# A change to a kernel

A Trainium2 kernel in Tile for eight cores. Each change is traced through the code before it is run; then its result is given, and at the end why.

## The inputs

From the reference program:

~~~python
kernel_name = 'mk_vit_tower_postln_d1_tok_img768_r4_138674'
~~~

The reference program's inputs, by name, type and shape, before any split over the cores:

~~~text
x: bfloat16 [8, 3, 512, 192]
L0_tok_freq_bands: bfloat16 [6]
L0_tok_W: bfloat16 [192, 6912]
L0_attn_w_qkv: bfloat16 [576, 192]
L0_attn_b_qkv: bfloat16 [576]
L0_attn_w_proj: bfloat16 [192, 192]
L0_attn_b_proj: bfloat16 [192]
L0_ffn_gate_w: bfloat16 [8, 192]
L0_ffn_w13: bfloat16 [8, 1024, 192]
L0_ffn_w2: bfloat16 [8, 192, 512]
L0_ffn_norm_w: bfloat16 [8, 192]
~~~

## The kernel

This version passes the check below.

~~~python
from contextlib import nullcontext
import numpy as np
import concourse.bass as bass
from concourse import mybir
from concourse.kernels.custom_comms.mesh import tile_mesh_allgather_device
dt = mybir.dt
A = mybir.AluOpType
AF = mybir.ActivationFunctionType
AX = mybir.AxisListType
ET = mybir.EngineType
BF, F16, F32, I32 = dt.bfloat16, dt.float16, dt.float32, dt.int32
R8 = ("core_a", "core_b", "hbm")
ALL = [list(range(8))]
CAP = 1280.0
SLOTS = 64
SINSCALE = 6.2831845 / 65536.0
def input_shard_spec():
    return {
        "x": (R8, None, None, None),
        "L0_tok_W": (R8, None),
        "L0_ffn_w13": (R8, None, None),
        "L0_ffn_w2": (R8, None, None),
        "L0_ffn_norm_w": (R8, None),
    }
def kernel(tc, ins, outs):
    nc = tc.nc
    V, S, G, T, Y = nc.vector, nc.scalar, nc.gpsimd, nc.tensor, nc.sync
    out = outs[0]
    with tc.sbuf_pool(name="cst", bufs=1) as cst, tc.sbuf_pool(name="wk", bufs=2) as wk, \
            tc.psum_pool(name="big", bufs=2) as pbig, tc.psum_pool(name="sm", bufs=4) as psm:
        def C(shape, d, name):
            return cst.tile(shape, d, name=name)
        def W(shape, d, name, bufs=2):
            return wk.tile(shape, d, name=name, bufs=bufs)
        def SM(shape, d):
            return psm.tile(shape, d, name="sm")
        def BIG(shape=(128, 2, 512), d=F32):
            return pbig.tile(list(shape), d, name="big")
        x_s = W([128, 4, 576], BF, "wsag", 1)
        xv = ins["x"][:, :, :, :].flatten().rearrange("(p t c) -> p t c", t=4, p=128)
        fqb = C([128, 6], BF, "fqb")
        w_s = C([96, 1536], BF, "w_s")
        w_r = C([24, 768], BF, "w_r")
        for j in range(4):
            (Y if j % 2 == 0 else S).dma_start(out=w_s[24 * j:24 * j + 24, :], in_=ins["L0_tok_W"][:, 1536 * j:1536 * j + 1536])
        S.dma_start(out=w_r[:], in_=ins["L0_tok_W"][:, 6144:6912])
        Y.dma_start(out=x_s[:, 0:2, :], in_=xv[:, 0:2, :])
        S.dma_start(out=fqb[:], in_=ins["L0_tok_freq_bands"][:].partition_broadcast(128))
        Y.dma_start(out=x_s[:, 2:4, :], in_=xv[:, 2:4, :])
        wq_s = C([96, 6, 192], BF, "wq_s")
        Y.dma_start(out=wq_s[:], in_=ins["L0_attn_w_qkv"][:, :].rearrange("(j p) c -> p j c", p=96))
        wp_s = C([96, 2, 192], BF, "wp_s")
        Y.dma_start(out=wp_s[:], in_=ins["L0_attn_w_proj"][:, :].rearrange("(j p) c -> p j c", p=96))
        idf = C([128, 128], F32, "idf")
        G.memset(idf[:], 0.0)
        G.affine_select(out=idf[:], in_=idf[:], compare_op=A.not_equal, fill=1.0, base=0, pattern=[[-1, 128]], channel_multiplier=1)
        idb = C([128, 128], BF, "idb")
        G.tensor_copy(idb[:], idf[:])
        off = C([128, 1], F32, "off")
        G.memset(off[0:64, :], 0.0)
        G.memset(off[64:128, :], 16384.0)
        qwa = C([128, 36, 32], BF, "qwa")
        qwb = C([65, 36, 32], BF, "qwb")
        hTa = C([128, 512], F16, "hTa")
        hTb = C([65, 512], F16, "hTb")
        oTa = C([128, 512], F16, "oTa")
        oTb = C([65, 512], F16, "oTb")
        fq = C([128, 6], F32, "fq")
        xT = C([128, 5, 512], BF, "xT")
        wv = w_s[:].rearrange("o (d k) -> o k d", k=12)
        wr = w_r[:].rearrange("o (d k) -> o k d", k=12)
        qkT = C([128, 3, 3, 512], F16, "qkT")
        em = C([128, 2], F32, "em")
        for k in range(2):
            G.memset(em[:, k:k + 1], 0.0)
            for m in range(2):
                p0 = 64 * m + 32 * k
                G.memset(em[p0:p0 + 32, k:k + 1], 1.0)
        Vt = C([128, 4, 12, 32], F16, "Vt")
        h32 = C([128, 4, 192], F32, "h32")
        wpa = C([128, 192], BF, "wpa")
        wpb = C([65, 192], BF, "wpb")
        PCS = [[0], [1, 2], [3, 4, 5]]
        mine = [C([128, 216 * len(p)], BF, f"wmine{k}") for k, p in enumerate(PCS)]
        ev = [C([128, 8, 216 * len(p)], BF, f"WT{k}") for k, p in enumerate(PCS)]
        WT = [e[:].rearrange("p r (j o) -> p r j o", o=24) for e in ev]
        WI = {i: (k, q) for k, p in enumerate(PCS) for q, i in enumerate(p)}
        dum = C([1, 1], F32, "dum")
        G.memset(dum[:], 0.0)
        deferred = []
        def x_transposes(hf):
            hs = slice(256 * hf, 256 * hf + 256)
            pa = BIG([128, 4, 256], BF)
            pb = SM([128, 256], BF)
            for tt in range(2):
                t = 2 * hf + tt
                c = slice(128 * tt, 128 * tt + 128)
                for d in range(4):
                    T.transpose(pa[:, d, c], x_s[:, t, 128 * d:128 * d + 128], idb[:])
                for s in range(2):
                    T.transpose(pb[64 * s:64 * s + 64, c], x_s[:, t, 512:576], idb[:])
            if hf == 0:
                S.copy(xT[:, 0:2, hs], pa[:, 0:2, :])
                V.tensor_copy(xT[:, 2:4, hs], pa[:, 2:4, :])
                V.tensor_copy(xT[:, 4, hs], pb[:])
            else:
                deferred.append(lambda: (V.tensor_copy(xT[:, 0:4, hs], pa[:]), V.tensor_copy(xT[:, 4, hs], pb[:])))
        def w_piece(pc):
            ps = SM([128, 9 * len(PCS[pc]), 24], BF)
            for q, i in enumerate(PCS[pc]):
                for s in range(2):
                    T.transpose(ps[:, 9 * q + 4 * s:9 * q + 4 * s + 4, :].rearrange("p j o -> p (j o)"), wv[:, 6 * s + i, :], idb[0:96, 0:96])
            for q, i in enumerate(PCS[pc]):
                for s in range(2):
                    T.transpose(ps[64 * s:64 * s + 64, 9 * q + 8, :], wr[:, 6 * s + i, :], idb[0:24, 0:24])
            if pc == 2:
                return lambda: V.tensor_copy(mine[pc][:], ps[:].rearrange("p j o -> p (j o)"))
            S.copy(mine[pc][:], ps[:].rearrange("p j o -> p (j o)"))
        def phase(hf, i, pool):
            hs = slice(256 * hf, 256 * hf + 256)
            ph = W([128, 9, 256], I32, "ph", 3)
            V.tensor_scalar(ph[:, 0:4, :], xT[:, 0:4, hs], fq[:, i:i + 1], None, A.mult)
            if not pool:
                V.tensor_scalar(ph[:, 4:8, :], xT[:, 0:4, hs], fq[:, i:i + 1], 16384.0, A.mult, A.add)
                V.tensor_scalar(ph[:, 8, :], xT[:, 4, hs], fq[:, i:i + 1], off[:, 0:1], A.mult, A.add)
            else:
                V.tensor_scalar(ph[:, 4:6, :], xT[:, 0:2, hs], fq[:, i:i + 1], 16384.0, A.mult, A.add)
                G.tensor_scalar(ph[:, 6:8, :], xT[:, 2:4, hs], fq[:, i:i + 1], 16384.0, A.mult, A.add)
                G.tensor_scalar(ph[:, 8, :], xT[:, 4, hs], fq[:, i:i + 1], off[:, 0:1], A.mult, A.add)
            return ph
        sins = []
        def sin(c, ph):
            ft = W([128, 9, 256], F16, "ft", 4)
            lo = ph[:].rearrange("p a b -> p (a b)").bitcast(dt.int16).rearrange("p (a b t) -> p a b t", t=2, b=256)[:, :, :, 0]
            if c == 0:
                parts = [(slice(0, 4), slice(0, 256)), (slice(4, 9), slice(0, 256))]
            elif c == 11:
                parts = [(slice(0, 9), slice(0, 128)), (slice(0, 9), slice(128, 256))]
            else:
                parts = [(slice(0, 9), slice(0, 256))]
            for a, b in parts:
                sins.append(S.activation(ft[:, a, b], lo[:, a, b], AF.Sin, scale=SINSCALE).ins)
            return ft
        def tok_mm(acc, i, ft, tts=(0, 1)):
            for tt in tts:
                for j in range(9):
                    T.matmul(acc[:, tt, :], lhsT=ft[:, j, 128 * tt:128 * tt + 128], rhs=WT[WI[i][0]][:, :, 9 * WI[i][1] + j, :],
                             start=(i == 0 and j == 0 and tt == 0), stop=(i == 5 and j == 8), skip_group_check=True)
        h16s = {}
        def h_evac(hf, acc, tts=(0, 1)):
            if hf not in h16s:
                h16s[hf] = W([128, 2, 192], F16, "h16")
            h16 = h16s[hf]
            for tt in tts:
                V.tensor_copy(h16[:, tt, :], acc[:, tt, :])
            return h16
        def h_tr(hf, h16):
            hs = slice(256 * hf, 256 * hf + 256)
            ph = SM([128, 2, 256], F16)
            for tt in range(2):
                T.transpose(ph[:, 0, 128 * tt:128 * tt + 128], h16[:, tt, 0:128], idh[:])
            for tt in range(2):
                T.transpose(ph[0:64, 1, 128 * tt:128 * tt + 128], h16[:, tt, 128:192], idh[:])
            return lambda: (V.tensor_copy(hTa[:, hs], ph[:, 0, :]), V.tensor_copy(hTb[0:64, hs], ph[0:64, 1, :]))
        def qk_mm(ps, w, qd, hs):
            hsl = slice(12 * w + 4 * qd, 12 * w + 4 * qd + 4)
            T.matmul(ps, lhsT=qwa[:, hsl, :].rearrange("p a b -> p (a b)"), rhs=hTa[:, hs], start=True, stop=False)
            T.matmul(ps, lhsT=qwb[:, hsl, :].rearrange("p a b -> p (a b)"), rhs=hTb[:, hs], start=False, stop=True)
        def qkv_qk(hf, w, q0, q1):
            hs = slice(256 * hf, 256 * hf + 256)
            ps = SM([128, q1 - q0, 256], F32)
            for qd in range(q0, q1):
                qk_mm(ps[:, qd - q0, :], w, qd, hs)
            def evac():
                if w:
                    V.tensor_copy(qkT[:, 2, q0:q1, hs], ps[:])
                else:
                    for k in range(2):
                        V.tensor_scalar(qkT[:, k, q0:q1, hs], ps[:], em[:, k:k + 1], None, A.mult)
            return evac
        def qkv_v(hf, acc):
            for tt in range(2):
                t = 2 * hf + tt
                ts = slice(128 * t, 128 * t + 128)
                ps = SM([128, 12, 17], F32)
                T.matmul(ps[:], lhsT=hTa[:, ts], rhs=qwa[:, 24:36, 0:17], start=True, stop=False)
                T.matmul(ps[:], lhsT=hTb[:, ts], rhs=qwb[:, 24:36, 0:17], start=False, stop=True)
                V.tensor_copy(Vt[:, t, :, 0:17], ps[:])
            V.tensor_copy(h32[:, 2 * hf:2 * hf + 2, :], acc[:])
        def prep_attn():
            pa = SM([128, 36, 16], BF)
            pb = SM([64, 36, 16], BF)
            for j in range(6):
                T.transpose(pa[:, 6 * j:6 * j + 6, :].rearrange("p a b -> p (a b)"), wq_s[:, j, 0:128], idb[0:96, 0:96])
                T.transpose(pb[:, 6 * j:6 * j + 6, :].rearrange("p a b -> p (a b)"), wq_s[:, j, 128:192], idb[0:96, 0:96])
            return lambda: (V.tensor_copy(qwa[:, :, 0:16], pa[:]), V.tensor_copy(qwb[0:64, :, 0:16], pb[:]))
        def prep_proj():
            pa = SM([128, 192], BF)
            pb = SM([64, 192], BF)
            for j in range(2):
                T.transpose(pa[:, 96 * j:96 * j + 96], wp_s[:, j, 0:128], idb[0:96, 0:96])
                T.transpose(pb[:, 96 * j:96 * j + 96], wp_s[:, j, 128:192], idb[0:96, 0:96])
            return lambda: (V.tensor_copy(wpa[:], pa[:]), V.tensor_copy(wpb[0:64, :], pb[:]))
        exps = []
        main = [True]
        groups = [(a, kp, hp) for a in range(2) for kp in range(2) for hp in range(6)]
        Sq, Pq, O = [], [], []
        def attn_s(a, kp, hp):
            qs = slice(256 * a, 256 * a + 256)
            Sx = BIG([128, 2, 2, 256])
            qd, k = hp // 2, hp % 2
            for kk in range(2):
                kt = 2 * kp + kk
                for j in range(2):
                    p0 = 64 * j
                    T.matmul(Sx[:, j, kk, :], lhsT=qkT[p0:p0 + 64, 2, qd, 128 * kt:128 * kt + 128],
                             rhs=qkT[p0:p0 + 64, k, qd, qs], start=True, stop=True, tile_position=(p0, 0))
            return Sx
        def attn_e(Sx):
            P = W([128, 2, 2, 256], BF, "P", 8)
            with tc.issue_after(sins[-1]) if main[0] else nullcontext():
                exps.append(S.activation(P[:].rearrange("p a b c -> p (a b c)"), Sx[:].rearrange("p a b c -> p (a b c)"), AF.Exp, scale=0.25).ins)
            return P
        def new_o():
            return SM([128, 2, 256], F32), SM([128, 256], F32)
        def attn_pv(g):
            a, kp, hp = groups[g]
            qd = hp // 2
            for kk in range(2):
                kt = 2 * kp + kk
                for j in range(4):
                    o = O[a][0][32 * j:32 * j + 32, qd, :] if qd < 2 else O[a][1][32 * j:32 * j + 32, :]
                    T.matmul(o, lhsT=Vt[:, kt, 4 * qd + j, :], rhs=Pq[g + j % 2][:, j // 2, kk, :],
                             start=(kp == 0 and kk == 0 and qd != 1), stop=(kp == 1 and kk == 1), skip_group_check=True, tile_position=(0, 32 * j))
        chunks = [(hf, i) for hf in range(2) for i in range(6)]
        idh = C([128, 128], F16, "idh")
        g_s = C([8, 192], BF, "g_s")
        w13_s = W([128, 8, 192], BF, "wy", 1)
        w2_s = C([96, 2, 512], BF, "w2_s")
        bp_s = C([96, 2], BF, "bp_s")
        nwa = C([128, 1], BF, "nwa")
        nwb = C([128, 1], BF, "nwb")
        ltm = C([128, 8, 8], F32, "ltm")
        ones = C([128, 128], BF, "ones")
        ut = C([128, 128], BF, "ut")
        uti = C([128, 128], BF, "uti")
        iota = C([128, SLOTS], BF, "iota")
        msk = C([128, 4, 10], BF, "msk")
        nhalf = C([128, 4], F32, "nhalf")
        G.memset(nhalf[:], -0.5)
        def small_loads():
            Y.dma_start(out=qwb[64:65, :, 0:16], in_=ins["L0_attn_b_qkv"][:].rearrange("(a h d) -> a h d", a=1, d=16))
            Y.dma_start(out=wpb[64:65, :], in_=ins["L0_attn_b_proj"][:].unsqueeze(0))
            nwv = ins["L0_ffn_norm_w"][:, :].flatten().unsqueeze(1)
            Y.dma_start(out=g_s[:], in_=ins["L0_ffn_gate_w"][:, :])
            Y.dma_start(out=bp_s[:], in_=ins["L0_attn_b_proj"][:].rearrange("(j p) -> p j", p=96))
            Y.dma_start(out=nwa[:], in_=nwv[0:128, :])
            for k in range(2):
                Y.dma_start(out=nwb[64 * k:64 * k + 64, :], in_=nwv[128:192, :])
        def late_loads(after):
            lds = [Y.dma_start(out=w13_s[:], in_=ins["L0_ffn_w13"][:, :, :].flatten().rearrange("(m p c) -> p m c", m=8, p=128)),
                   Y.dma_start(out=w2_s[:], in_=ins["L0_ffn_w2"][:, :, :].flatten().rearrange("(j p h) -> p j h", p=96, h=512))]
            for ld in lds:
                tc.add_manual_dep(ld.ins, after.name, mybir.DependencyInfo(mybir.DependencyClass.Sync, mybir.DependencyReason.DATA), reason="after the W exchange")
            pid = Y.partition_id()
            tab = np.zeros((8, 8, 8), np.float32)
            for r in range(8):
                tab[r, :r, :] = 1.0
            ltab = nc.inline_tensor(tab.reshape(8, 64))
            Y.dma_start(out=ltm[:].rearrange("p r e -> p (r e)"), in_=ltab[bass.ds(pid, 1), :].partition_broadcast(128).rearrange("p a f -> p (a f)"))
        def late_consts():
            G.memset(ones[:], 1.0)
            G.memset(ut[:], 1.0)
            G.affine_select(out=ut[:], in_=ut[:], compare_op=A.is_gt, fill=0.0, base=0, pattern=[[1, 128]], channel_multiplier=-1)
            G.memset(uti[:], 1.0)
            G.affine_select(out=uti[:], in_=uti[:], compare_op=A.is_ge, fill=0.0, base=0, pattern=[[1, 128]], channel_multiplier=-1)
            G.iota(iota[:], pattern=[[1, SLOTS]], base=1, channel_multiplier=0, allow_small_or_imprecise_dtypes=True)
        EW1 = C([128, 8, 1536], F16, "EW1")
        EW2 = C([128, 8, 768], F16, "EW2")
        def prep_gate():
            gm = C([8, 1], F32, "gm")
            gc = C([8, 192], F32, "gc")
            gr = C([8, 192], F32, "gr")
            gs3 = C([8, 3, 192], BF, "gs3")
            wpx = C([96, 2, 193], BF, "wpx")
            G.tensor_copy(wpx[:, :, 0:192], wp_s[:])
            G.tensor_copy(wpx[:, :, 192], bp_s[:])
            V.tensor_reduce(gm[:], g_s[:], AX.X, A.add)
            V.tensor_scalar(gm[:], gm[:], 1.0 / 192.0, None, A.mult)
            V.tensor_scalar(gc[:], g_s[:], gm[:, 0:1], None, A.subtract)
            yield
            V.tensor_copy(gs3[:, 0, :], gc[:])
            V.tensor_tensor(gr[:], gc[:], gs3[:, 0, :], A.subtract)
            V.tensor_copy(gs3[:, 1, :], gr[:])
            V.tensor_tensor(gs3[:, 2, :], gr[:], gs3[:, 1, :], A.subtract)
            yield
            pg = SM([128, 2, 8], F32)
            T.transpose(pg[:, 0, :], gc[:, 0:128], idf[0:8, 0:8])
            T.transpose(pg[0:64, 1, :], gc[:, 128:192], idf[0:8, 0:8])
            pj = SM([96, 2, 3, 8], BF)
            for j in range(2):
                for k in range(3):
                    T.transpose(pj[:, j, k, :], gs3[:, k, 96 * j:96 * j + 96], idb[0:8, 0:8])
            yield
            gj = C([96, 2, 24], BF, "gj")
            V.tensor_copy(gj[:], pj[:].rearrange("p j k e -> p j (k e)"))
            V.tensor_copy(gha[:, 0:8], pg[:, 0, :])
            V.tensor_copy(ghb[0:64, 0:8], pg[0:64, 1, :])
            V.tensor_tensor(gha[:, 8:16], pg[:, 0, :], gha[:, 0:8], A.subtract)
            V.tensor_tensor(ghb[0:64, 8:16], pg[0:64, 1, :], ghb[0:64, 0:8], A.subtract)
            yield
            pw = SM([128, 2, 24], F32)
            for j in range(2):
                T.matmul(pw[:, 0, :], lhsT=wpx[:, j, 0:128], rhs=gj[:, j, :], start=(j == 0), stop=(j == 1), skip_group_check=True)
            for j in range(2):
                T.matmul(pw[0:65, 1, :], lhsT=wpx[:, j, 128:193], rhs=gj[:, j, :], start=False, stop=(j == 1), skip_group_check=True)
            yield
            wsum = C([128, 2, 8], F32, "wsum")
            V.tensor_reduce(wsum[:, 0, :], pw[:, 0, :].rearrange("p (k e) -> p e k", e=8), AX.X, A.add)
            V.tensor_reduce(wsum[0:65, 1, :], pw[0:65, 1, :].rearrange("p (k e) -> p e k", e=8), AX.X, A.add)
            V.tensor_copy(wga[:, 0:8], wsum[:, 0, :])
            V.tensor_copy(wgb[:, 0:8], wsum[0:65, 1, :])
            V.tensor_tensor(wga[:, 8:16], wsum[:, 0, :], wga[:, 0:8], A.subtract)
            V.tensor_tensor(wgb[:, 8:16], wsum[0:65, 1, :], wgb[:, 0:8], A.subtract)
        def prep_ffn():
            me = W([128, 2304], F16, "ft", 4)
            ps = SM([128, 8, 128], BF)
            for m in range(8):
                T.transpose(ps[:, m, :], w13_s[:, m, 0:128], idb[:])
            yield
            V.tensor_scalar(me[:, 0:1024], ps[:].rearrange("p a b -> p (a b)"), nwa[:, 0:1], None, A.mult)
            yield
            ps = SM([128, 4, 128], BF)
            for m in range(8):
                p0 = 64 * (m // 4)
                T.transpose(ps[p0:p0 + 64, m % 4, :], w13_s[:, m, 128:192], idb[:])
            yield
            V.tensor_scalar(me[:, 1024:1536], ps[:].rearrange("p a b -> p (a b)"), nwb[:, 0:1], None, A.mult)
            yield
            ps = SM([128, 4, 192], BF)
            for k in range(4):
                for j in range(2):
                    T.transpose(ps[:, k, 96 * j:96 * j + 96], w2_s[:, j, 128 * k:128 * k + 128], idb[0:96, 0:96])
            yield
            V.tensor_copy(me[:, 1536:2304], ps[:].rearrange("p a b -> p (a b)"))
            with tc.collective(replica_groups=ALL, shared_outs=[EW1[:], EW2[:]], sems=2) as cc:
                i1 = cc.remote_dma_broadcast_einops(EW1[:], me[:, 0:1536], remote_sem=cc.sems[0], repeat="R p f -> S p R f")
                i2 = cc.remote_dma_broadcast_einops(EW2[:], me[:, 1536:2304], remote_sem=cc.sems[1], repeat="R p f -> S p R f")
                cc.wait_inc(cc.sems[0], i1, acquire=[EW1[:]])
                cc.wait_inc(cc.sems[1], i2, acquire=[EW2[:]])
        def v_bound():
            V.tensor_reduce(vb[:, 0:1], Vt[:, :, :, 0:16], AX.XYZ, A.max, apply_absolute_value=True)
            V.tensor_scalar(vb[:, 0:1], vb[:, 0:1], 16.0, None, A.is_lt)
        wga = C([128, 16], F16, "wga")
        wgb = C([65, 16], F16, "wgb")
        gha = C([128, 16], F16, "gha")
        ghb = C([65, 16], F16, "ghb")
        vb = C([128, 2], F32, "vb")
        def rsqrt(v, n, name):
            y = W([128, n], F32, name + "_y")
            G.tensor_tensor(y[:], v, nhalf[:, 0:n], A.pow)
            return y
        x1 = C([128, 4, 192], F32, "x1")
        wgt = C([128, 4, 8], F32, "wgt")
        z = C([128, 4, 256], F16, "z")
        zg = W([128, 2, 2, 8, 2 * SLOTS], F16, "ph", 3)
        Pm = W([128, 2, 8, 2 * SLOTS], F16, "ft", 4)
        def post_half(a):
            qs = slice(256 * a, 256 * a + 256)
            tl = slice(2 * a, 2 * a + 2)
            o16 = W([128, 2, 12, 16], F16, "o16")
            rec = W([128, 2, 12], F32, "rec")
            zs = W([128, 2, 12], F32, "zsum")
            oU = W([128, 3, 256], F16, "oU")
            def evac_o(dst, src):
                if a:
                    S.activation(dst, src, AF.Copy, scale=0.0625)
                else:
                    V.tensor_scalar(dst, src, 0.0625, None, A.mult)
            evac_o(oU[:, 0:2, :], O[a][0][:])
            yield
            pt = SM([128, 2, 12, 32], F16)
            def norm_tr(q0, q1):
                for qt in range(2):
                    for qd in range(q0, q1):
                        T.transpose(pt[:, qt, 4 * qd:4 * qd + 4, :].rearrange("p h d -> p (h d)"), oU[:, qd, 128 * qt:128 * qt + 128], idh[:])
            def norm(q0, q1):
                hh = slice(4 * q0, 4 * q1)
                V.tensor_copy(zs[:, :, hh], pt[:, :, hh, 16])
                V.reciprocal(rec[:, :, hh], zs[:, :, hh])
                V.tensor_tensor(o16[:, :, hh, :], pt[:, :, hh, 0:16], rec[:, :, hh].unsqueeze(3).to_broadcast([128, 2, 4 * (q1 - q0), 16]), A.mult)
            norm_tr(0, 2)
            yield
            norm(0, 2)
            evac_o(oU[:, 2, :], O[a][1][:])
            yield
            norm_tr(2, 3)
            yield
            norm(2, 3)
            yield
            po = SM([128, 2, 256], F16)
            ov = o16[:].rearrange("p t h d -> p t (h d)")
            for qt in range(2):
                T.transpose(po[:, 0, 128 * qt:128 * qt + 128], ov[:, qt, 0:128], idh[:])
            for qt in range(2):
                T.transpose(po[0:64, 1, 128 * qt:128 * qt + 128], ov[:, qt, 128:192], idh[:])
            yield
            V.tensor_copy(oTa[:, qs], po[:, 0, :])
            V.tensor_copy(oTb[0:64, qs], po[0:64, 1, :])
            yield
            yv = W([128, 2, 192], F32, "yv")
            st = W([128, 2, 6], F32, "st")
            mv = W([128, 2, 2], F32, "mv")
            lr = W([128, 2, 8], F32, "lr")
            m8 = W([128, 2, 8], F32, "m8")
            ps = SM([128, 2, 256], F32)
            for qt in range(2):
                ts = slice(256 * a + 128 * qt, 256 * a + 128 * qt + 128)
                terms = [(oTa, wga, 16), (oTb, wgb, 16), (hTa, gha, 16), (hTb, ghb, 16)]
                for k, (l, r, n) in enumerate(terms):
                    T.matmul(ps[:, qt, 192:192 + n], lhsT=l[:, ts], rhs=r[0:l.shape[0], 0:n], start=(qt == 0 and k == 0), stop=(k == 3), skip_group_check=True)
            for qt in range(2):
                ts = slice(256 * a + 128 * qt, 256 * a + 128 * qt + 128)
                T.matmul(ps[:, qt, 0:192], lhsT=oTa[:, ts], rhs=wpa[:], start=False, stop=False, skip_group_check=True)
                T.matmul(ps[:, qt, 0:192], lhsT=oTb[:, ts], rhs=wpb[:], start=False, stop=True, skip_group_check=True)
            yield
            V.tensor_reduce(lr[:], ps[:, :, 192:208].rearrange("p q (s e) -> p q e s", e=8), AX.X, A.add)
            for qt in range(2):
                V.max(out=m8[:, qt, :], in_=lr[:, qt, :])
            V.tensor_tensor(msk[:, tl, 0:8], lr[:], m8[:, :, 1:2].to_broadcast([128, 2, 8]), A.is_ge)
            V.tensor_tensor(yv[:], ps[:, :, 0:192], h32[:, tl, :], A.add)
            yield
            pq = SM([128, 2, 8], F32)
            T.matmul(pq[:], lhsT=uti[:], rhs=msk[:, tl, 0:8], start=True, stop=True)
            yield
            for qt in range(2):
                V.bn_stats(st[:, qt, :], yv[:, qt, :])
            for qt in range(2):
                V.bn_aggr(mv[:, qt, :], st[:, qt, :])
            sl = W([128, 2, 8], BF, "sl")
            V.tensor_tensor(sl[:], pq[:], msk[:, tl, 0:8], A.mult)
            ve = W([128, 2, 2], F32, "ve")
            V.tensor_scalar(ve[:, 0, :], mv[:, :, 1], 1e-5, None, A.add)
            V.tensor_scalar(ve[:, 1, :], mv[:, :, 1], 1.0 + 0.25e-6, 0.25e-11, A.mult, A.add)
            rs = rsqrt(ve[:].rearrange("p a b -> p (a b)"), 4, "r1")
            yield
            for qt in range(2):
                t = 2 * a + qt
                V.tensor_tensor(Pm[:, a, :, SLOTS * qt:SLOTS * qt + SLOTS], iota[:].unsqueeze(1).to_broadcast([128, 8, SLOTS]), sl[:, qt, :].unsqueeze(2).to_broadcast([128, 8, SLOTS]), A.is_equal)
                V.tensor_scalar(z[:, t, 0:192], yv[:, qt, :], mv[:, qt, 0:1], rs[:, 2 + qt:3 + qt], A.subtract, A.mult)
                V.tensor_copy(z[:, t, 192:256], z[:, t, 128:192])
                G.tensor_scalar(x1[:, t, :], yv[:, qt, :], mv[:, qt, 0:1], rs[:, qt:qt + 1], A.subtract, A.mult)
                if qt == 0:
                    yield
            bz = W([128, 4], F32, "bz")
            V.tensor_reduce(bz[:, 0:1], zs[:].rearrange("p a h -> p (a h)"), AX.X, A.max)
            V.tensor_reduce(bz[:, 1:2], zs[:].rearrange("p a h -> p (a h)"), AX.X, A.min)
            V.tensor_reduce(bz[:, 2:3], sl[:].rearrange("p a e -> p (a e)"), AX.X, A.max)
            V.tensor_scalar(bz[:, 0:1], bz[:, 0:1], 3750.0, None, A.is_lt)
            V.tensor_scalar(bz[:, 1:2], bz[:, 1:2], 0.0625, None, A.is_gt)
            V.tensor_scalar(msk[:, 2 * a, 9:10], bz[:, 2:3], float(SLOTS) + 0.5, None, A.is_lt)
            V.tensor_tensor(bz[:, 0:1], bz[:, 0:1], bz[:, 1:2], A.mult)
            V.tensor_tensor(msk[:, 2 * a, 8:9], bz[:, 0:1], vb[:, 0:1], A.mult)
            yield
            for qt in range(2):
                t = 2 * a + qt
                pgs = []
                for k in range(2):
                    pg = SM([128, 8, SLOTS], F32)
                    T.matmul(pg[:], lhsT=z[:, t, 128 * k:128 * k + 128], rhs=Pm[:, a, :, SLOTS * qt:SLOTS * qt + SLOTS], start=True, stop=True)
                    pgs.append(pg)
                yield
                if a:
                    S.copy(zg[:, a, 0, :, SLOTS * qt:SLOTS * qt + SLOTS], pgs[0][:])
                else:
                    V.tensor_copy(zg[:, a, 0, :, SLOTS * qt:SLOTS * qt + SLOTS], pgs[0][:])
                S.copy(zg[:, a, 1, :, SLOTS * qt:SLOTS * qt + SLOTS], pgs[1][:])
                yield
            mid = W([128, 2], F32, "mid")
            V.tensor_tensor(mid[:], m8[:, :, 0], m8[:, :, 1], A.add)
            dl = W([128, 2, 8], F32, "dl")
            V.scalar_tensor_tensor(dl[:], mid[:].unsqueeze(2).to_broadcast([128, 2, 8]), -0.5, lr[:], A.mult, A.add)
            for qt in range(2):
                S.activation(dl[:, qt, :], dl[:, qt, :], AF.Tanh, scale=rs[:, qt:qt + 1])
            V.scalar_tensor_tensor(wgt[:, tl, :], dl[:], 1.0, msk[:, tl, 0:8], A.add, A.mult)
        cw = C([128, 4, 8], F32, "cw")
        pos = C([128, 4, 8], F32, "pos")
        bs = C([128, 8, 8], F32, "bs")
        base = C([128, 8], F32, "base")
        cwb = C([128, 4, 8], F16, "cwb")
        cnt = C([128, 10], F32, "cnt")
        fl = C([1, 2], F32, "fl")
        fli = C([1, 2], I32, "fli")
        sc1 = C([128, 4], F32, "sc1")
        allc = C([128, 8, 10], F32, "allc")
        Pw = W([128, 2, 8, 2 * SLOTS], F16, "ft", 4)
        def counts():
            pc = SM([128, 10], F32)
            for t in range(4):
                T.matmul(pc[:], lhsT=ones[:], rhs=msk[:, t, :], start=(t == 0), stop=(t == 3))
            V.tensor_copy(cnt[:], pc[:])
            tile_mesh_allgather_device(tc, allc[:], cnt[:], "R p f -> S p R f", replica_groups=ALL)
        def route():
            pp = SM([128, 8], F32)
            for t in range(4):
                T.matmul(pp[:], lhsT=ut[:], rhs=msk[:, t, 0:8], start=(t == 0), stop=(t == 3))
            V.tensor_copy(pos[:, 0, :], pp[:])
            for t in range(3):
                V.tensor_tensor(pos[:, t + 1, :], pos[:, t, :], msk[:, t, 0:8], A.add)
            yield
            if main[0]:
                V.tensor_reduce(fl[:], allc[0:1, :, 8:10].rearrange("p r e -> p e r"), AX.X, A.min)
                V.tensor_copy(fli[:], fl[:])
            V.tensor_tensor(bs[:], allc[:, :, 0:8], ltm[:], A.mult)
            V.tensor_reduce(base[:], bs[:].rearrange("p r e -> p e r"), AX.X, A.add)
            V.tensor_scalar(base[:], base[:], -1.0, CAP, A.mult, A.add)
            yield
            V.tensor_tensor(pos[:], pos[:], base[:].unsqueeze(1).to_broadcast([128, 4, 8]), A.is_lt)
            V.scalar_tensor_tensor(cw[:], pos[:], 0.5, wgt[:], A.mult, A.mult)
            V.tensor_reduce(sc1[:], cw[:], AX.X, A.add)
            V.tensor_scalar(sc1[:], sc1[:], 1.0, None, A.add)
            V.tensor_copy(cwb[:], cw[:])
            for t in range(4):
                if t % 2 == 0:
                    yield
                c = slice(SLOTS * (t % 2), SLOTS * (t % 2) + SLOTS)
                G.tensor_tensor(Pw[:, t // 2, :, c], Pm[:, t // 2, :, c], cwb[:, t, :].unsqueeze(2).to_broadcast([128, 8, SLOTS]), A.mult)
        ys = W([128, 2, 8, 192], F16, "wsag", 1)
        GU, HID = {}, {}
        def moe_up(a, e):
            wa = EW1[:, e, 0:1024].rearrange("p (m h) -> p m h", h=128)
            wb = EW1[:, e, 1024:1536].rearrange("p (m h) -> p m h", h=128)
            gu = BIG([128, 2, 4, 128])
            for j in range(4):
                for w in range(2):
                    T.matmul(gu[:, w, j, :], lhsT=wa[:, 4 * w + j, :], rhs=zg[:, a, 0, e, :], start=(j == 0), stop=False, skip_group_check=True)
            for j in range(4):
                for w in range(2):
                    T.matmul(gu[:, w, j, :], lhsT=wb[64 * w:64 * w + 64, j, :], rhs=zg[64 * w:64 * w + 64, a, 1, e, :], start=False, stop=True, skip_group_check=True)
            sg = W([128, 4, 128], F16, "sg", 3)
            S.activation(sg[:], gu[:, 0], AF.Silu)
            hid = W([128, 4, 128], F16, "hid", 3)
            V.tensor_tensor(hid[:], gu[:, 1], sg[:], A.mult)
            HID[a, e] = hid
        def moe_down(a, e):
            w2 = EW2[:, e, :].rearrange("p (k d) -> p k d", d=192)
            py = SM([128, 192], F32)
            for k in range(4):
                T.matmul(py[:], lhsT=HID[a, e][:, k, :], rhs=w2[:, k, :], start=(k == 0), stop=(k == 3))
            S.copy(ys[:, a, e, :], py[:])
        yo = W([128, 4, 192], F32, "wy", 1)
        PTs = {}
        def scat_prep(a):
            pt = SM([128, 8, 128], F16)
            for e in range(8):
                T.transpose(pt[:, e, :], Pw[:, a, e, :], idh[:])
            PTs[a] = W([128, 8, 128], F16, "PT")
            S.copy(PTs[a][:], pt[:])
        def final(a, dense=False):
            acc = [] if dense else [SM([128, 192], F32), SM([128, 192], F32)]
            for e in range(0 if dense else 8):
                if e == 7:
                    yield
                for tt in range(2):
                    T.matmul(acc[tt][:], lhsT=PTs[a][64 * tt:64 * tt + 64, e, :], rhs=ys[64 * tt:64 * tt + 64, a, e, :],
                             start=(e == 0), stop=(e == 7), skip_group_check=True)
            yield
            st = W([128, 2, 6], F32, "fst")
            mv = W([128, 2, 2], F32, "fmv")
            for tt in range(2):
                t = 2 * a + tt
                if not dense:
                    V.scalar_tensor_tensor(yo[:, t, :], x1[:, t, :], sc1[:, t:t + 1], acc[tt][:], A.mult, A.add)
            for tt in range(2):
                t = 2 * a + tt
                V.bn_stats(st[:, tt, :], yo[:, t, :])
            for tt in range(2):
                V.bn_aggr(mv[:, tt, :], st[:, tt, :])
            yield
            ve = W([128, 2], F32, "fve")
            V.tensor_scalar(ve[:], mv[:, :, 1], 1e-5, None, A.add)
            rs = rsqrt(ve[:], 2, "rf")
            ob = W([128, 384], BF, "ob")
            for tt in range(2):
                t = 2 * a + tt
                V.tensor_scalar(ob[:, 192 * tt:192 * tt + 192], yo[:, t, :], mv[:, tt, 0:1], rs[:, tt:tt + 1], A.subtract, A.mult)
            ag = W([128, 8, 384], BF, "ph", 3)
            tile_mesh_allgather_device(tc, ag[:], ob[:], "R p f -> S p R f", replica_groups=ALL)
            ov = out[:, :, :].rearrange("r (p t) c -> p r (t c)", t=4)
            Y.dma_start(out=ov[:, :, 384 * a:384 * a + 384], in_=ag[:])
        def run(gen, n=1):
            for _ in range(n):
                next(gen, None)
        with tc.manual_schedule(engines={ET.PE, ET.DVE, ET.Activation, ET.Pool}):
            S.activation(dum[:], dum[:], AF.Sin)
            V.memset(hTa[:], 0.0)
            pw0 = BIG()
            for k in range(7):
                T.matmul(pw0[:, k % 2, :], lhsT=hTa[:, 0:128], rhs=hTa[:], start=True, stop=True)
            G.tensor_copy(idh[:], idf[:])
            V.memset(qwa[:], 0.0)
            V.memset(qwb[:], 0.0)
            V.memset(qwb[64:65, 12:24, 16:17], 64.0)
            V.memset(qwb[64:65, 24:36, 16:17], 1.0)
            V.memset(hTb[64:65, :], 1.0)
            V.memset(oTb[64:65, :], 1.0)
            V.memset(Vt[:], 0.0)
            V.memset(msk[:], 0.0)
            V.memset(ghb[64:65, :], 0.0)
            V.tensor_scalar(fq[:], fqb[:], 65536.0, None, A.mult)
            w_piece(0)
            x_transposes(0)
            w_piece(1)
            wp2 = w_piece(2)
            phs = {0: phase(0, 0, False)}
            x_transposes(1)
            fts = {0: sin(0, phs[0])}
            phs[1] = phase(*chunks[1], False)
            wp2()
            accs = [SM([128, 2, 192], F32), SM([128, 2, 192], F32)]
            dl_ = {}
            pgt = prep_gate()
            def tok_step(c):
                hf, i = chunks[c]
                if c + 1 < 12:
                    fts[c + 1] = sin(c + 1, phs[c + 1])
                if c + 2 < 12:
                    phs[c + 2] = phase(*chunks[c + 2], c + 2 >= 5)
                if c == 0:
                    small_loads()
                if c == 1:
                    deferred.pop()()
                if c == 2:
                    dl_["pw"]()
                if c in (3, 4):
                    run(pgt)
                if c == 4:
                    late_loads(sins[6])
                if c == 5:
                    dl_["pp"]()
                if c == 6:
                    run(pgt)
                    dl_["h16"] = h_evac(0, accs[0])
                if c == 7:
                    dl_["hq"]()
                    run(pgt)
                if c == 9:
                    dl_["k01"]()
                    dl_["q01"]()
                if c == 11:
                    dl_["k2"]()
                    dl_["q2"]()
                    tok_mm(accs[hf], i, fts[c], (0,))
                    for g in range(3):
                        if g == 2:
                            Sq.append(attn_s(*groups[g]))
                        Pq.append(attn_e(Sq[g]))
                    h_evac(1, accs[1], (0,))
                    tok_mm(accs[hf], i, fts[c], (1,))
                else:
                    tok_mm(accs[hf], i, fts[c])
                if c == 0:
                    dl_["pw"] = prep_attn()
                if c == 4:
                    dl_["pp"] = prep_proj()
                if c == 5:
                    run(pgt)
                if c == 6:
                    dl_["hq"] = h_tr(0, dl_["h16"])
                    run(pgt)
                if c == 7:
                    dl_["k01"] = qkv_qk(0, 1, 0, 2)
                    dl_["q01"] = qkv_qk(0, 0, 0, 2)
                    late_consts()
                if c == 9:
                    for g in range(2):
                        Sq.append(attn_s(*groups[g]))
                if c == 10:
                    dl_["k2"] = qkv_qk(0, 1, 2, 3)
                    dl_["q2"] = qkv_qk(0, 0, 2, 3)
            with tc.collective(replica_groups=ALL, shared_outs=[e[:] for e in ev], sems=3) as cc:
                def send(k):
                    return cc.remote_dma_broadcast_einops(ev[k][:], mine[k][:], remote_sem=cc.sems[k], repeat="R p f -> S p R f")
                def recv(k, inc):
                    cc.wait_inc(cc.sems[k], inc, acquire=[ev[k][:]])
                i0 = send(0)
                i1 = send(1)
                recv(0, i0)
                recv(1, i1)
                i2 = send(2)
                recv(2, i2)
            for c in range(12):
                tok_step(c)
            h16 = h_evac(1, accs[1], (1,))
            def grp(g):
                Sq.append(attn_s(*groups[g]))
                Pq.append(attn_e(Sq[g]))
            grp(3)
            h_tr(1, h16)()
            grp(4)
            ke = qkv_qk(1, 1, 0, 2)
            grp(5)
            ke()
            qkv_v(0, accs[0])
            grp(6)
            qkv_qk(1, 1, 2, 3)()
            qkv_v(1, accs[1])
            grp(7)
            O.append(new_o())
            attn_pv(0)
            pf, p0, p1 = prep_ffn(), post_half(0), post_half(1)
            qe = []
            def q_pe(q0, q1):
                qe.append(qkv_qk(1, 0, q0, q1))
            def q_dve():
                qe.pop()()
            pv = {9: 2, 11: 4, 12: 6, 13: 8, 14: 10, 15: 12, 16: 14, 18: 16, 20: 18, 22: 20}
            extra = {
                8: [lambda: run(pf, 2)],
                9: [lambda: run(pf, 2)],
                10: [lambda: run(pf), lambda: q_pe(0, 2)],
                11: [q_dve],
                12: [v_bound],
                13: [lambda: q_pe(2, 3)],
                14: [lambda: run(p0), q_dve],
                15: [lambda: run(p0)],
                16: [lambda: run(p0, 2)],
                17: [lambda: run(p0, 2)],
                18: [lambda: run(p0, 2)],
                19: [lambda: run(p0, 3)],
                20: [lambda: run(p0)],
                21: [lambda: run(p0)],
                22: [lambda: run(p0, 2)],
                23: [lambda: run(p0), lambda: run(p1)],
            }
            run(pf)
            for g in range(8, 24):
                grp(g)
                if g == 15:
                    run(p0)
                    O.append(new_o())
                if g in pv:
                    attn_pv(pv[g])
                for f in extra[g]:
                    f()
            S.activation(dum[:], dum[:], AF.Silu)
            attn_pv(22)
            run(p1)
            for e in range(8):
                if e:
                    run(p1)
                moe_up(0, e)
                if e == 0:
                    run(p1)
                if e > 0:
                    moe_down(0, e - 1)
                if e != 4:
                    run(p1)
                if e == 4:
                    run(p0)
                if e == 6:
                    counts()
            rt = route()
            f0, f1 = final(0), final(1)
            for e in range(8):
                if e == 0:
                    run(p1)
                if e in (2, 3):
                    run(rt)
                moe_up(1, e)
                if e == 0:
                    moe_down(0, 7)
                    run(p1)
                else:
                    moe_down(1, e - 1)
                if e == 1:
                    run(rt)
                if e == 4:
                    run(rt, 9)
                    scat_prep(0)
                if e == 5:
                    run(f0, 2)
                    scat_prep(1)
                if e == 6:
                    run(f0, 9)
                if e == 7:
                    run(f1)
            moe_down(1, 7)
            run(f1, 9)
        def row_max(t):
            ts = slice(128 * t, 128 * t + 128)
            mx = W([128, 12], F32, "rec")
            nm = W([128, 12, 32], F16, "o16")
            V.memset(nm[:], 0.0)
            for hp in range(6):
                qd, k = hp // 2, hp % 2
                Sx = BIG([128, 2, 512])
                for j in range(2):
                    p0 = 64 * j
                    T.matmul(Sx[:, j, :], lhsT=qkT[p0:p0 + 64, k, qd, ts], rhs=qkT[p0:p0 + 64, 2, qd, :], start=True, stop=True, tile_position=(p0, 0))
                V.tensor_reduce(mx[:].rearrange("p (q j k) -> p q j k", j=2, k=2)[:, qd, :, k], Sx[:], AX.X, A.max)
            V.tensor_scalar(nm[:, :, 16], mx[:], -1.0 / 64.0, None, A.mult)
            pn = SM([128, 3, 128], F16)
            for qd in range(3):
                T.transpose(pn[:, qd, :], nm[:, 4 * qd:4 * qd + 4, :].rearrange("p h d -> p (h d)"), idh[:])
            for k in range(2):
                V.scalar_tensor_tensor(qkT[:, k, :, ts], pn[:], em[:, k:k + 1], qkT[:, k, :, ts], A.mult, A.add)
        def moe_dense():
            zT = W([128, 2, 512], F16, "P", 8)
            for t in range(4):
                pz = SM([128, 2, 128], F16)
                for k in range(2):
                    T.transpose(pz[:, k, :], z[:, t, 128 * k:128 * k + 128], idh[:])
                V.tensor_copy(zT[:, :, 128 * t:128 * t + 128], pz[:])
            for t in range(4):
                V.tensor_scalar(yo[:, t, :], x1[:, t, :], sc1[:, t:t + 1], None, A.mult)
            for e in range(8):
                wa = EW1[:, e, 0:1024].rearrange("p (m h) -> p m h", h=128)
                wb = EW1[:, e, 1024:1536].rearrange("p (m h) -> p m h", h=128)
                w2 = EW2[:, e, :].rearrange("p (k d) -> p k d", d=192)
                hid = W([128, 4, 512], F16, "ft", 4)
                for j in range(4):
                    gu = BIG()
                    for w in range(2):
                        T.matmul(gu[:, w, :], lhsT=wa[:, 4 * w + j, :], rhs=zT[:, 0, :], start=True, stop=False)
                    for w in range(2):
                        T.matmul(gu[:, w, :], lhsT=wb[64 * w:64 * w + 64, j, :], rhs=zT[64 * w:64 * w + 64, 1, :], start=False, stop=True)
                    sg = W([128, 512], F16, "sg", 3)
                    S.activation(sg[:], gu[:, 0, :], AF.Silu)
                    V.tensor_tensor(hid[:, j, :], gu[:, 1, :], sg[:], A.mult)
                for tp in range(2):
                    py = SM([128, 2, 192], F32)
                    for q in range(2):
                        t = 2 * tp + q
                        for k in range(4):
                            T.matmul(py[:, q, :], lhsT=hid[:, k, 128 * t:128 * t + 128], rhs=w2[:, k, :], start=(q == 0 and k == 0), stop=(k == 3), skip_group_check=True)
                    for q in range(2):
                        t = 2 * tp + q
                        V.scalar_tensor_tensor(yo[:, t, :], py[:, q, :], cw[:, t, e:e + 1], yo[:, t, :], A.mult, A.add)
        main[0] = False
        soft = nc.values_load(fli[0:1, 0:1], min_val=0, max_val=256)
        slot = nc.values_load(fli[0:1, 1:2], min_val=0, max_val=256)
        with tc.If(soft + slot < 512):
            with tc.If(soft < 256):
                for t in range(4):
                    row_max(t)
                for a in range(2):
                    O[a] = new_o()
                    for g in range(12 * a, 12 * a + 12):
                        Pq[g] = attn_e(attn_s(*groups[g]))
                        if g % 2 == 1:
                            attn_pv(g - 1)
                    run(post_half(a), 20)
                counts()
                run(route(), 3)
            moe_dense()
            for a in range(2):
                run(final(a, True), 9)
~~~

## The check

Each version is built for the chip and then run in the instruction-level simulator with its race detector on. The run must end, and the outputs must be finite and agree with the reference within bounds. A version can fail by a data race, a semaphore race, a deadlock, NaN or inf, wrong values, a read of memory that it has not written, or a refusal by the build. The simulator fills memory that was never written with NaN and refuses most reads of bytes that still belong to an earlier tile. Tile gives a tile its slot at its first write; tiles of one tag take their slots in the order in which the code first writes them, while other ready work may be reordered; a deadlock over slots is found when the kernel is built.

## Change 1, to the kernel above

~~~diff
--- before.py
+++ after.py
@@ -222,16 +222,19 @@
                 exps.append(S.activation(P[:].rearrange("p a b c -> p (a b c)"), Sx[:].rearrange("p a b c -> p (a b c)"), AF.Exp, scale=0.25).ins)
             return P
         def new_o():
-            return SM([128, 2, 256], F32), SM([128, 256], F32)
+            return SM([128, 2, 256], F32), SM([128, 2, 256], F32)
         def attn_pv(g):
             a, kp, hp = groups[g]
             qd = hp // 2
             for kk in range(2):
                 kt = 2 * kp + kk
                 for j in range(4):
-                    o = O[a][0][32 * j:32 * j + 32, qd, :] if qd < 2 else O[a][1][32 * j:32 * j + 32, :]
+                    o = O[a][0][32 * j:32 * j + 32, qd, :] if qd < 2 else O[a][1][32 * j:32 * j + 32, 0, :]
                     T.matmul(o, lhsT=Vt[:, kt, 4 * qd + j, :], rhs=Pq[g + j % 2][:, j // 2, kk, :],
                              start=(kp == 0 and kk == 0 and qd != 1), stop=(kp == 1 and kk == 1), skip_group_check=True, tile_position=(0, 32 * j))
+        def keep_warm(n):
+            for _ in range(n):
+                T.matmul(O[1][1][:, 1, :], lhsT=hTa[:, 0:128], rhs=hTa[:, 0:256], start=False, stop=True, skip_group_check=True)
         chunks = [(hf, i) for hf in range(2) for i in range(6)]
         idh = C([128, 128], F16, "idh")
         g_s = C([8, 192], BF, "g_s")
@@ -392,7 +395,7 @@
             norm_tr(0, 2)
             yield
             norm(0, 2)
-            evac_o(oU[:, 2, :], O[a][1][:])
+            evac_o(oU[:, 2, :], O[a][1][:, 0, :])
             yield
             norm_tr(2, 3)
             yield
@@ -452,6 +455,21 @@
                 G.tensor_scalar(x1[:, t, :], yv[:, qt, :], mv[:, qt, 0:1], rs[:, qt:qt + 1], A.subtract, A.mult)
                 if qt == 0:
                     yield
+            yield
+            for qt in range(2):
+                t = 2 * a + qt
+                pgs = []
+                for k in range(2):
+                    pg = SM([128, 8, SLOTS], F32)
+                    T.matmul(pg[:], lhsT=z[:, t, 128 * k:128 * k + 128], rhs=Pm[:, a, :, SLOTS * qt:SLOTS * qt + SLOTS], start=True, stop=True)
+                    pgs.append(pg)
+                yield
+                for k in range(2):
+                    if a:
+                        S.copy(zg[:, a, k, :, SLOTS * qt:SLOTS * qt + SLOTS], pgs[k][:])
+                    else:
+                        V.tensor_copy(zg[:, a, k, :, SLOTS * qt:SLOTS * qt + SLOTS], pgs[k][:])
+                yield
             bz = W([128, 4], F32, "bz")
             V.tensor_reduce(bz[:, 0:1], zs[:].rearrange("p a h -> p (a h)"), AX.X, A.max)
             V.tensor_reduce(bz[:, 1:2], zs[:].rearrange("p a h -> p (a h)"), AX.X, A.min)
@@ -462,20 +480,6 @@
             V.tensor_tensor(bz[:, 0:1], bz[:, 0:1], bz[:, 1:2], A.mult)
             V.tensor_tensor(msk[:, 2 * a, 8:9], bz[:, 0:1], vb[:, 0:1], A.mult)
             yield
-            for qt in range(2):
-                t = 2 * a + qt
-                pgs = []
-                for k in range(2):
-                    pg = SM([128, 8, SLOTS], F32)
-                    T.matmul(pg[:], lhsT=z[:, t, 128 * k:128 * k + 128], rhs=Pm[:, a, :, SLOTS * qt:SLOTS * qt + SLOTS], start=True, stop=True)
-                    pgs.append(pg)
-                yield
-                if a:
-                    S.copy(zg[:, a, 0, :, SLOTS * qt:SLOTS * qt + SLOTS], pgs[0][:])
-                else:
-                    V.tensor_copy(zg[:, a, 0, :, SLOTS * qt:SLOTS * qt + SLOTS], pgs[0][:])
-                S.copy(zg[:, a, 1, :, SLOTS * qt:SLOTS * qt + SLOTS], pgs[1][:])
-                yield
             mid = W([128, 2], F32, "mid")
             V.tensor_tensor(mid[:], m8[:, :, 0], m8[:, :, 1], A.add)
             dl = W([128, 2, 8], F32, "dl")
@@ -727,11 +731,11 @@
                 16: [lambda: run(p0, 2)],
                 17: [lambda: run(p0, 2)],
                 18: [lambda: run(p0, 2)],
-                19: [lambda: run(p0, 3)],
-                20: [lambda: run(p0)],
-                21: [lambda: run(p0)],
-                22: [lambda: run(p0, 2)],
-                23: [lambda: run(p0), lambda: run(p1)],
+                19: [lambda: run(p0, 2), lambda: keep_warm(1)],
+                20: [lambda: run(p0), lambda: keep_warm(1)],
+                21: [lambda: run(p0), lambda: keep_warm(2)],
+                22: [lambda: run(p0, 2), lambda: keep_warm(2)],
+                23: [lambda: run(p0, 2), lambda: run(p1)],
             }
             run(pf)
             for g in range(8, 24):
@@ -745,6 +749,7 @@
                     f()
             S.activation(dum[:], dum[:], AF.Silu)
             attn_pv(22)
+            keep_warm(4)
             run(p1)
             for e in range(8):
                 if e:
@@ -752,39 +757,40 @@
                 moe_up(0, e)
                 if e == 0:
                     run(p1)
-                if e > 0:
-                    moe_down(0, e - 1)
-                if e != 4:
+                if e > 1:
+                    moe_down(0, e - 2)
+                if e not in (4, 5):
                     run(p1)
                 if e == 4:
                     run(p0)
-                if e == 6:
-                    counts()
+                if e == 5:
+                    run(p0)
             rt = route()
             f0, f1 = final(0), final(1)
             for e in range(8):
                 if e == 0:
                     run(p1)
-                if e in (2, 3):
+                if e in (4, 5):
                     run(rt)
                 moe_up(1, e)
+                if e < 2:
+                    moe_down(0, 6 + e)
+                else:
+                    moe_down(1, e - 2)
                 if e == 0:
-                    moe_down(0, 7)
+                    counts()
                     run(p1)
-                else:
-                    moe_down(1, e - 1)
-                if e == 1:
+                if e == 2:
                     run(rt)
-                if e == 4:
-                    run(rt, 9)
+                if e == 6:
                     scat_prep(0)
-                if e == 5:
+                    run(rt)
+                if e == 7:
                     run(f0, 2)
                     scat_prep(1)
-                if e == 6:
-                    run(f0, 9)
-                if e == 7:
-                    run(f1)
+            moe_down(1, 6)
+            run(f0, 9)
+            run(f1)
             moe_down(1, 7)
             run(f1, 9)
         def row_max(t):
~~~

### Trace

1. Hunks in the diff's order.
 - `new_o`: the second O tile (tag "sm") grows from [128, 256] to [128, 2, 256] F32, one 2 KiB bank.
 - `attn_pv` writes `O[a][1][.., 0, :]`.
 - `keep_warm(n)` is new: PE matmuls into `O[1][1][:, 1, :]`.
 - The evacuation reads `O[a][1][:, 0, :]`.
 - `post_half`: a new `yield` follows the z/x1 loop. The pgs/zg block moves ahead of the bz block, and for a=0 both zg copies are on V.
 - The `extra` table: p0's runs move at 19 and 23, and keep_warm calls are added.
 - `keep_warm(4)` follows `attn_pv(22)`.
 - First MoE loop: moe_down lags by two, p1's second run skips e=4 and e=5, p0 runs at both, and counts leaves.
 - Second loop: counts moves to e=0; route, scat_prep and final move later.

2. O tile shape. 2*256*4 = 2048 bytes is exactly one bank, and "sm" already holds tiles of that size. `O[a][1]` is indexed in `attn_pv`, `keep_warm` and the evacuation, all of them with three indices now. The fallback's `O[a] = new_o()` goes through the same code. Closed.

3. Do the keep_warm matmuls spoil column block 0? Group 16 = (1, 0, 4) has qd=2 and is the first writer of `O[1][1]`, at g=18 through `pv[18] = 16`. Its first matmul in each quadrant j has start=True, and those four clear the bits of the whole bank over all 128 partitions. The PSUM page of the Trainium skill gives this zero region as bank times quadrants written. keep_warm first runs at g=19, with start=False. It finds the bits of columns 256..511 clear, overwrites, and later adds.
 Group 17 is not issued separately, because `attn_pv(16)` takes Pq[16] and Pq[17]. `attn_pv(22)` has kp=1, so start=False, and block 0 keeps its sums. hTa is f16 and written, and the output is F32 [128, 256]. Block 1 is never read. The last four keep_warm matmuls come before p1's step that evacuates block 0, and Tile orders that read. Closed.

4. Segments of the new `post_half`, each ending at a yield:
 - 1 evac O[0]; 2 norm_tr; 3 norm and evac O[1]; 4 norm_tr(2,3); 5 norm(2,3)
 - 6 po; 7 oT copies; 8 ps; 9 lr/msk/yv; 10 pq; 11 stats/rs
 - 12 z for qt=0; 13 z for qt=1 (new yield)
 - 14 pgs for qt=0; 15 copies; 16 pgs for qt=1; 17 copies
 - 18 bz and the flag columns msk 8 and 9; 19 mid/dl/wgt, then the end.
 
 The old generator had 18, with bz inside 13 and wgt in 18.

5. p0's runs: g14 1; g15 2 (the explicit run) and 3; g16 to 5; g17 to 7; g18 to 9; g19 to 11; g20 12; g21 13; g22 to 15; g23 to 17. zg[:, 0] is complete before `moe_up(0, 0)`. Then e=4 gives 18 and e=5 gives 19. p0 finishes.

6. p1's runs: g23 1; after keep_warm(4) 2; e0 3, 4; e1 5, 6; e2 7, 8; e3 9, 10; e4 11; e5 12; e6 13, 14; e7 15, 16. Second loop at e=0: 17 before `moe_up(1, 0)`, so zg[:, 1] is written in time. Then `counts()`, then `run(p1)` gives 18. No further `run(p1)` exists.
 - Segment 18 writes msk[:, 2, 8:10] after counts has read all of msk. The flag columns for t=2 are still the memset zeros, so at most 128 is counted for each flag instead of 256, and the fallback would be entered.
 - Segment 19 for a=1 never runs, so wgt[:, 2:4, :] is written by nothing in the main part. The old count was 13 at e5 and 18 at the second loop's e=0, so wgt was complete there.

7. Who reads wgt? Route's third segment: `V.scalar_tensor_tensor(cw[:], pos[:], 0.5, wgt[:], A.mult, A.mult)`, over all four t. wgt is a "cst" tile with no memset, so half of what this line reads was never written.

8. Route's segments: 1 pp/pos; 2 fl/base; 3 pos/cw/sc1/cwb up to the yield at t=0; 4 Pw for t=0, 1 up to the yield at t=2; 5 Pw for t=2, 3. The runs in the second loop are `if e == 2` (1), `if e in (4, 5)` (2 and 3), and at e=6 `scat_prep(0)` followed by `run(rt)` (4). Segment 3 does run, at e=5, so the read of step 7 is reached.

9. Is Pw written before scat_prep? `T.transpose(pt[:, e, :], Pw[:, a, e, :], idh[:])` with a=0 is issued at e=6, ahead of segment 4, which is the first write to Pw. Pw has no write before this read and therefore no slot at all, since a slot comes with the first write. At e=7 `scat_prep(1)` reads Pw[:, 1], which segment 5 should write, and segment 5 is never run: no `run(rt)` remains in the main part. The old code had `run(rt, 9)` before `scat_prep(0)`. No reordering rescues it.

10. Slots of "sm" (4).
 - g22: O[1][0], O[1][1] and two pgs make 4, and the copies come directly after.
 - g23: again 4, then p1's segment 1 frees O[1][0].
 - e0: O[1][1] and pt, then segment 3 frees the former.
 - e1 to e5: po, ps or pq plus a py copied at once.
 - e6/e7: two pgs plus py.
 - End: f0's two acc tiles, scat_prep(1)'s pt and py make at most 4.
 
 No cycle.

11. Lag of two in moe_down: hid has 3 buffers. `moe_up(0, 2)` holds hid 0, 1, 2 and then `moe_down(0, 0)` frees one. At the seam, (0,6), (0,7) and (1,0) are live, then `moe_down(0, 6)` runs. The last are `moe_down(1, 6)` after the loop and `moe_down(1, 7)`. ys for a=0 is complete at e=1, before f0 reads it at e=7. Closed.

12. Weighing. Two reads have no writer before them on any schedule: Pw in scat_prep, a tile with no write before the read, and wgt[:, 2:4] in route. The misplaced flags would only steer to the fallback, which recomputes everything, but it comes after these reads. Both may show as NaN as well, yet for wgt the root and first event is the read itself, and Pw does not even have a slot then. The forecast is a failure by a read of memory never written.

Verdict before the run: it reads memory that it has not written, or goes out of bounds (chance of passing: 2 in 100).

### Result

The version read memory that it had not written, or went out of bounds.

~~~text
concourse.bass_interp.WorkerFailure: Worker process crashed during simulation: 1 (exit code 1), 2 (exit code 1), 3 (exit code 1), 4 (exit code 1), 5 (exit code 1), 6 (exit code 1), 7 (exit code 1), 8 (exit code 1)
Worker 1 raised RuntimeError: Attempt to read data for sbuf tensor wgt_183 (id: 58) accessed memory that's partially uninitialized
(The other workers' errors are in this exception's `raised`, and on stderr.)
~~~

## Trying a fix

Step 6 found it: `wgt_183` is `wgt`, whose columns for t=2, 3 await p1's segment 19. Route's third segment makes the partial read of step 7. The same slip, of too few or late runs, is mended for `counts` (step 6) and `scat_prep` (step 9).

~~~diff
--- before.py
+++ after.py
@@ -779,4 +779,5 @@
                     moe_down(1, e - 2)
                 if e == 0:
+                    run(p1)
                     counts()
                     run(p1)
@@ -784,6 +785,6 @@
                     run(rt)
                 if e == 6:
+                    run(rt, 9)
                     scat_prep(0)
-                    run(rt)
                 if e == 7:
                     run(f0, 2)
~~~

p1 now runs segment 18 before `counts` and 19 after it, so the flags and all of `wgt` are written before route's third segment. Route's segments 4 and 5 write both halves of `Pw` before either `scat_prep`. Segments 18 and 19 take no "sm" tile and `pc` comes after the zg copies, so no slot cycle appears. What remains is a hidden fault in the later final stage or around `keep_warm`; passing is likely. Chance of passing: 88 in 100.

The patched version passed the check.

The pass confirms that p1's added `run(p1)` and `run(rt, 9)` ahead of `scat_prep(0)` suffice in the simulator; the patched version was not run on a chip. The patch cures the fault. No run tested either hunk alone, so the Pw mend rests on the code. It gives up `scat_prep(0)` ahead of `run(rt)` and puts `counts` one p1 segment later. Route's fifth segment could also run at e=7, before `scat_prep(1)`.

## Why change 1 failed

The rule that decides the case is the stated check's: a version fails by a read of memory that it has not written. Change 1 adds a `yield`, which makes 19 segments, and drops p1's second run at e=5, which leaves 18 runs. Segment 19, the only writer of `wgt[:, 2:4, :]` in the main part, therefore never runs. In the first kernel the generator had one segment fewer, and the run that reached p1's last segment came before `moe_up(1, 0)`, ahead of every reader in route; the `run(p1)` after it did nothing.

Nothing shown says that a chip would stop the read; the main path would take whatever bytes lie in `wgt[:, 2:4, :]`. With the flag columns of t=2 still zero, `soft + slot` would be at most 256, below 512, so the fallback would likely redo `post_half` and the output; not run, final harm unclear.

The trace in hindsight. Steps 6 to 8 decided it, and their counts recompute.

Step 12 is false in "recomputes everything": the fallback reuses Vt, h32, EW1 and EW2, and its route stops at segment 3, so Pw is not rebuilt.

Step 12 also left the order of the two reads open; the code puts the read at e=5 ahead of `scat_prep(0)` at e=6, and the message fits that. The Pw fault of step 9 was real by the code, but no message shown reports it. The patched version has neither it nor the late flags: route has run all 5 segments before `scat_prep(0)`. Its pass also agrees with steps 3, 10 and 11 in the simulator.

To carry over. When a yield is added to a generator or its runs are moved, recount segments against runs for every instance, and check that each buffer's writing segment runs before the first reader.
